# A change to a kernel

A Trainium2 kernel in raw Bass. Each change is traced through the code before it is run; then its result is given, and at the end why.

## The inputs

From the reference program:

~~~python
kernel_name = 'mk_vit_tower_d2_tok_img1024_r4_e839d7'
~~~

The reference program's inputs, by name, type and shape:

~~~text
x: float32 [16, 3, 96, 96]
L0_tok_ln1_w: float32 [768]
L0_tok_ln1_b: float32 [768]
L0_tok_lin_w: float32 [768, 256]
L0_tok_lin_b: float32 [256]
L0_tok_ln2_w: float32 [256]
L0_tok_ln2_b: float32 [256]
L0_tok_pos_embedding: float32 [1, 37, 256]
L0_tok_cls_token: float32 [1, 1, 256]
L0_attn_Wq: float32 [256, 256]
L0_attn_bq: float32 [256]
L0_attn_Wkv: float32 [32, 256]
L0_attn_bkv: float32 [32]
L0_attn_Wo: float32 [256, 256]
L0_attn_bo: float32 [256]
L0_ffn_gate_w: float32 [256, 8]
L0_ffn_gate_bias: float32 [8]
L0_ffn_w_gate: float32 [8, 256, 128]
L0_ffn_w_up: float32 [8, 256, 128]
L0_ffn_w_down: float32 [8, 128, 256]
L0_ffn_sw_gate: float32 [256, 256]
L0_ffn_sw_up: float32 [256, 256]
L0_ffn_sw_down: float32 [256, 256]
L1_attn_Wq: float32 [256, 256]
L1_attn_bq: float32 [256]
L1_attn_Wk: float32 [256, 256]
L1_attn_Wv: float32 [256, 256]
L1_attn_bv: float32 [256]
L1_attn_Wo: float32 [256, 256]
L1_attn_bo: float32 [256]
L1_attn_lna_w: float32 [256]
L1_attn_lnc_w: float32 [16]
L1_attn_lnd_w: float32 [16]
L1_attn_Wlq: float32 [16, 16]
L1_attn_blq: float32 [16]
L1_attn_Wlk: float32 [16, 16]
L1_attn_blk: float32 [16]
L1_attn_Wlv: float32 [16, 16]
L1_attn_blv: float32 [16]
L1_attn_temp: float32 []
L1_attn_threshold: float32 []
L1_attn_factor: float32 []
L1_ffn_w_gate: float32 [768, 256]
L1_ffn_w_up: float32 [768, 256]
L1_ffn_w_down: float32 [256, 768]
~~~

## The kernel

This version passes the check below. Parts that the changes do not touch are left out, as marked.

~~~python
from contextlib import ExitStack
import concourse.bass as bass
from concourse import mybir
F32 = mybir.dt.float32
ALU = mybir.AluOpType
ACT = mybir.ActivationFunctionType
AX = mybir.AxisListType
P = 128
B = 16
NG = 6
T = NG * NG + 1
PS = 16
NC = 3
D = 256
KD = D // P
HD = 16
NH = 8
NT = B * T
TT = 5
LAST = NT - (TT - 1) * P
NP = TT * P
CB = B // 2
CH = CB * T
KW = NH * T
G3 = 3 * T
# ... lines 26 to 51 left out
KSCALE = HD ** -0.25
# ... lines 53 to 55 left out
N_ATTN_W = 6 + 1 + 6 + 1
def fills():
    f = []
    for t in range(TT):
        f.append((("ad", t), "act"))
# ... lines 61 to 92 stand in the diff
    f.append((("lgT",), "act"))
    for e in range(NX + 1):
        if e < NX:
            for c in range(2):
                f.append((("g", e, c), "act"))
                f.append((("u", e, c), "dve"))
        if 1 <= e <= NE or e == NX:
            for i in range(3):
                f.append((("d", min(e - 1, NE), i), "dve"))
    f.extend((("fw", n), "dve" if n % 2 else "act") for n in range(9))
    for i in range(3):
        f.append((("xT", 2, i), "dve" if i == 1 else "act"))
    us = range(2)
    f.extend((("nc", "q", 1, u), "dve") for u in us)
    f.extend((("nc", "k", 1, u), "act") for u in us)
    f.extend((("vt", u), "dve") for u in us)
    f.extend((("nv", 1, u), "act") for u in us)
    f.extend((("nc", "k", 2, u), "act") for u in us)
    f.extend((("vr", 0, j), "dve") for j in range(2))
    f.extend((("nv", 2, u), "act") for u in us)
    for a in (1, 2, 3):
        f.append((("fS", a, 0), "dve"))
        f.append((("fV", a), "act"))
        f.append((("fS", a, 1), "dve"))
        if a == 1:
            f.extend((("vr", 0, j), "dve") for j in range(2, 4))
            f.extend((("vr", 1, j), "dve") for j in range(4))
        else:
            f.extend((("out", a - 1, u), "act") for u in us)
        f.extend((("fPT", a, u), "act") for u in us)
        if a == 1:
            f.append((("nc", "k", 3, 0), "act"))
        if a == 3:
            f.append((("df",), "dve"))
        f.extend((("O", a, u), "dve") for u in us)
        if a == 1:
            f.append((("nc", "k", 3, 1), "act"))
        f.extend((("OT", a, u), "dve") for u in us)
        if a < 3:
            f.extend((("nc", "q", a + 1, u), "dve") for u in us)
        if a == 1:
            f.extend((("nv", 3, u), "act") for u in us)
    f.extend((("out", 3, u), "dve") for u in us)
    for i in range(3):
        f.append((("wo", 1, i), "dve"))
    for i in range(3):
        f.append((("xT", 3, i), "dve" if i == 1 else "act"))
    f.extend((("ga", o, c), "act") for o in range(FC) for c in range(2))
    for c in range(len(UC)):
        f.append((("up", c), "act"))
        if c == 0:
            f.append((("mx", 1), "dve"))
    f.extend((("mx", n), "dve") for n in (2, 3, 4))
# ... lines 146 to 155 left out
OWN, TWICE, THRICE = (2, 6, 9)
INTO_Q = (7, 10)
KEY_POWER = (1, 5, 8)
def build(nc, i, out):
    with ExitStack() as ctx:
        def sb(name, *shape):
            return ctx.enter_context(nc.sbuf_tensor(name, list(shape), F32))
        def sem(name):
            return ctx.enter_context(nc.semaphore(name))
# ... lines 165 to 199 left out
        raw = {n: cut(small, KD * D).rearrange("p (o i) -> p o i", o=KD) for n in ("q0", "o0")}
# ... lines 201 to 208 left out
        xT = sb("xT", P, KD, NP)
        att = sb("att", P, KD * NP)
        attT = att[:, :].rearrange("p (k t) -> p k t", k=KD)
        wT = {n: sb("wT_" + n, P, KD, D) for n in raw}
        composed = {"q": wT["q1"], 1: wT["k1"], 2: k_two, 3: k_three}
        wkvT = sb("wkvT", P, KD, 2, HD)
# ... lines 215 to 219 left out
        bq8 = sb("bq8", 2 * NH, NH, HD)
        bqh = sb("bqh", P, 2 * NH)
        bv_row = sb("bv_row", P, HD)
        vb = sb("vb", G3, 6, HD)
# ... lines 224 to 261 left out
        ident = sb("ident", P, P)
        ones = sb("ones", P, P)
        head_of = sb("head_of", P, NH)
        slot_of = sb("slot_of", G3, 3)
        mean_m = sb("mean_m", P, NH, HD)
        rep_i = sb("rep_i", HD, NH, HD)
        rep_c = sb("rep_c", HD, NH, HD)
# ... lines 269 to 274 left out
        wl = sb("wl", HD, 3, HD)
        wl8 = sb("wl8", HD, 3, NH, HD)
        blr = sb("blr", HD, 3)
        wlT = sb("wlT", P, 11, P)
        bl = sb("bl", P, 4)
        cst = sb("cst", P, 16)
# ... lines 281 to 285 left out
        c_bq1, c_bv1, c_lna = cols[:, 14:16], cols[:, 16:18], cols[:, 18:20]
        c_bk0 = cols[:, 20:21]
        c_lnc, c_lnd, c_temp, c_thr, c_fac = (cols[:, n:n + 1] for n in range(22, 27))
        c_hbq1 = cols[:, 28:30]
        q_w = sb("q_w", P, 3)
        k_w = sb("k_w", P, 3, NH)
# ... lines 292 to 300 left out
        first = sb("first", T, 2)
# ... lines 302 to 320 left out
        (patch_w_in, cols_in, attn_w_in, rows_in, pos_in, moe_in, ffn_in, out_stored) = (
            sem(n) for n in ("patch_w_in", "cols_in", "attn_w_in", "rows_in", "pos_in", "moe_in", "ffn_in",
# ... lines 323 to 329 left out
        values_in = sem("values_in")
# ... lines 331 to 353 left out
        wl8_ready = sem("wl8_ready")
# ... lines 355 to 362 left out
        silu_scaled = sem("silu_scaled")
        silu_on_grid = sem("silu_on_grid")
# ... lines 365 to 370 stand in the diff
            who, nth = NTH[key]
            eng.wait_ge(emptied_by[who], nth)
        def bank_of(key):
            return banks[FILL[key] % 8]
        def take(eng, key):
            filled(eng, key)
            return bank_of(key)
# ... lines 378 to 383 left out
        def _(sp):
# ... lines 385 to 395 left out
            for col, name in ((c_bq1, "L1_attn_bq"), (c_bv1, "L1_attn_bv"), (c_lna, "L1_attn_lna_w")):
# ... lines 397 to 399 left out
            sp.dma_start(bv_row[:, :], kv[HD:2 * HD].partition_broadcast(P)).then_inc(cols_in, 16)
            for col, v in ((c_bk0, kv[0:HD]), (c_lnc, i["L1_attn_lnc_w"]), (c_lnd, i["L1_attn_lnd_w"])):
                sp.dma_start(col, v.unsqueeze(0).to_broadcast([NH, HD]).unsqueeze(2)).then_inc(cols_in, 16)
# ... lines 403 to 408 left out
            for k in range(KD):
                rows = slice(k * P, (k + 1) * P)
                sp.dma_start(w_eg[:, k, :, :], i["L0_ffn_w_gate"][:, rows, :].rearrange("e p i -> p e i")).then_inc(moe_in, 16)
                sp.dma_start(w_eu[:, k, :, :], i["L0_ffn_w_up"][:, rows, :].rearrange("e p i -> p e i")).then_inc(moe_in, 16)
# ... lines 413 to 415 left out
            filled(sp, ("cst",))
            for n, name in enumerate(("w_gate", "w_up")):
                sp.dma_start(fraw[n].rearrange("p (o i) -> p o i", o=FC),
                             i["L1_ffn_" + name].rearrange("(o p) i -> p o i", p=P)).then_inc(ffn_in, 16)
            sp.dma_start(fraw[2].rearrange("p (o i) -> p o i", o=KD),
                         i["L1_ffn_w_down"].rearrange("(o p) i -> p o i", p=P)).then_inc(ffn_in, 16)
# ... lines 422 to 428 left out
        def _(pool):
            links = [0]
            def link(ins):
                links[0] += 1
                ins.then_inc(pool_chain, 1)
                pool.wait_ge(pool_chain, links[0])
# ... lines 435 to 477 left out
            pool.wait_ge(values_in, 1)
# ... lines 479 to 492 left out
            pool.wait_ge(scales_in_use, 1)
# ... lines 494 to 500 left out
            def spread(a, u, heads_):
                keys = keys_n[:, u, 0:CF].rearrange("p (m k) -> p m k", m=B)
                for n in heads_:
                    ins = pool.tensor_scalar(fkeys[a - 1][:, u, :, n, :], keys, k_w[:, a - 1, n:n + 1], 1.0, ALU.mult, ALU.mult)
# ... lines 505 to 519 left out
        def _(act):
            links = [0]
            def link(ins):
                links[0] += 1
                ins.then_inc(act_chain, 1)
                act.wait_ge(act_chain, links[0])
            def empty(ins):
                ins.then_inc(emptied_by["act"], 1)
# ... lines 528 to 530 left out
            for name, arg in (("q0", "L0_attn_Wq"), ("o0", "L0_attn_Wo"), ("q1", "L1_attn_Wq"),
                              ("k1", "L1_attn_Wk"), ("v1", "L1_attn_Wv"), ("o1", "L1_attn_Wo")):
                act.dma_start(raw[name], i[arg].rearrange("(o p) i -> p o i", p=P)).then_inc(attn_w_in, 16)
            act.dma_start(raw_kv[0:2 * HD, :], i["L0_attn_Wkv"]).then_inc(attn_w_in, 16)
            for n, name in enumerate(("lq", "lk", "lv")):
                act.dma_start(wl[:, n, :], i["L1_attn_W" + name]).then_inc(attn_w_in, 16)
                act.dma_start(blr[:, n:n + 1], i["L1_attn_b" + name].unsqueeze(1), allow_slow_non_contiguous=True).then_inc(attn_w_in, 16)
            act.dma_start(gate_w[:, :, :], i["L0_ffn_gate_w"].rearrange("(k p) e -> p k e", p=P)).then_inc(attn_w_in, 16)
            roots = [0]
            def inverse_root(rows, cols, scale=1.0, bias=eps_c):
                roots[0] += 1
                act.wait_ge(var_ready, roots[0])
                link(act.activation(var[0:rows, cols], mv[0:rows, cols, 1], ACT.Ln, scale=scale, bias=bias[0:rows, 0:1]))
                act.activation(rstd[0:rows, cols], var[0:rows, cols], ACT.Exp, scale=-0.5).then_inc(rstd_ready, 1)
            def root_of_tiles(j):
                inverse_root(P if j < 2 else LAST, slice(2 * j, min(2 * j + 2, TT)))
# ... lines 547 to 549 left out
            for t in range(TT):
                n = P if t < TT - 1 else LAST
                b = take(act, ("ad", t))
                empty(act.copy(addend[0:n, t, :], b[0:n, 0:D + 1]))
            act.wait_ge(cols_in, 16 * N_COLS)
            for g in range(2):
                for k in range(1, 6, 2):
# ... lines 557 to 572 stand in the diff
                    tiles = 2 if j < 2 else 1
                    for k in range(KD):
                        dst = xT[:, k, 2 * j * P:(2 * j + tiles) * P].rearrange("p (t c) -> p t c", c=P)
                        src = b[:, 0:tiles * D].rearrange("p (t k c) -> p t k c", k=KD, c=P)[:, :, k, :]
                        if scales is None:
                            ins = act.copy(dst, src)
                        else:
# ... lines 580 to 585 stand in the diff
                if g == 1:
                    emptied(act, ("bq",))
                    act.wait_ge(attn_cleared, 1)
                for x in range(min(3, 2 * NH - 3 * g)):
                    n = 3 * g + x
                    ins = act.activation(qT_bth[:, n], b[:, x * 4 * T:(x + 1) * 4 * T].rearrange("p (b t) -> p b t", b=4),
                                         ACT.Identity, bias=bqh[:, n:n + 1])
                empty(ins)
            def exps(u, j):
                emptied(act, ("S", u, j))
                v = probs[:, u, :, 2 * j:2 * j + 2, :]
                act.activation(v, v, ACT.Exp).then_inc(exp_done, 1)
            def probs_turned(u, t):
                b = take(act, ("PT", u, t))
                n = min(P, R - t * P)
                empty(act.copy(probsT[u][:, :, t * P:t * P + n], b[0:G3, 0:3 * P].rearrange("p (g r) -> p g r", g=3)[:, :, 0:n]))
            def heads_out(u, g):
                b = take(act, ("PV", u, g))
# ... lines 604 to 615 stand in the diff
                act.copy(cst[:, 6:10], b[:, 6:10])
                act.activation(cst[:, 11:13], b[:, 11:13], ACT.Identity, bias=bl[:, 1:2])
                act.copy(cst[:, 10:11], bl[:, 1:2])
# ... lines 619 to 635 stand in the diff
                heads_out(0, g)
            for t in range(0, RT, 2):
# ... lines 638 to 640 left out
            def weight_turned(n):
                w, j = n // 3, n % 3
                b = take(act, ("fw", n))
                if w < 2:
# ... lines 645 to 651 stand in the diff
                empty(act.copy(logits[:, c * NP // 2:(c + 1) * NP // 2], b[0:NE, 0:NP // 2]))
            b = take(act, ("lgT",))
# ... lines 654 to 667 left out
            act.wait_ge(scales_in_use, 1)
# ... lines 669 to 677 left out
            def keys_root(a, u):
                b = take(act, ("nv", a, u))
# ... lines 680 to 683 left out
                emptied(act, ("nv", a, u))
# ... lines 685 to 797 left out
        def _(dve):
            links = [0]
            def link(ins):
                links[0] += 1
                ins.then_inc(dve_chain, 1)
                dve.wait_ge(dve_chain, links[0])
# ... lines 804 to 809 left out
            def empty(ins):
                ins.then_inc(emptied_by["dve"], 1)
# ... lines 812 to 814 left out
            def variance_given(ins, between=None):
                roots[0] += 1
                ins.then_inc(var_ready, 1)
                if between:
                    between()
                dve.wait_ge(rstd_ready, roots[0])
            def make_table():
# ... lines 822 to 827 left out
                dve.tensor_copy(table[:, D:D + 1], first[:, 1:2])
                link(dve.scalar_tensor_tensor(out=table[:, 0:D], in0=r_ln2b[0:T, :], scalar=first[:, 1:2],
                                              in1=table[:, 0:D], op0=ALU.mult, op1=ALU.add))
                dve.tensor_copy(first[:, 0:1], ident[0:T, 0:1]).then_inc(table_ready, 1)
# ... lines 832 to 835 left out
            def layer_norm(n, stats, between=None, each=None):
# ... lines 837 to 841 left out
                variance_given(ins, between)
# ... lines 843 to 861 left out
            variance_given(ins, make_table)
# ... lines 863 to 870 left out
            dve.tensor_scalar(mean_m[:, :, :], head_of[:, :].unsqueeze(2).to_broadcast([P, NH, HD]), 1.0 / HD, None, ALU.mult)
            id16 = ident[0:HD, 0:HD].unsqueeze(1).to_broadcast([HD, NH, HD])
            dve.tensor_scalar(rep_i[:, :, :], id16, 0.0, None, ALU.add)
            dve.tensor_scalar(rep_c[:, :, :], id16, -1.0 / HD, None, ALU.add)
            dve.wait_ge(cols_in, 16 * N_COLS)
            for n in range(3):
                ins = dve.tensor_scalar(temps[:, 0, n:n + 1], c_temp, 0.005 * n, None, ALU.add)
            link(ins)
# ... lines 879 to 884 stand in the diff
                    empty(dve.tensor_scalar(patch_columns(k, g), patches_turned(b),
                                            c_ln1w[:, k:k + 1], c_ln1b[:, k:k + 1], ALU.mult, ALU.add))
            dve.wait_ge(rows_in, 16 * 5)
# ... lines 888 to 893 stand in the diff
                cs = slice(ts.start, ts.stop)
                v = h[0:n, cs, :]
                empty(dve.tensor_tensor(v, b[0:n, 0:len(ts) * D].rearrange("p (t n) -> p t n", t=len(ts)),
                                        r_lin[0:n, :].unsqueeze(1).to_broadcast([n, len(ts), D]), ALU.add))
                emptied(dve, ("y", j))
                for t in ts:
                    ins = dve.bn_stats(st[0:n, t, :], h[0:n, t, :])
# ... lines 901 to 907 stand in the diff
                    ins = dve.tensor_scalar(h[0:n, t, :], h[0:n, t, :], mv[0:n, t, 0:1], masked[0:n, t:t + 1],
                                            ALU.subtract, ALU.mult)
                link(ins)
                link(dve.tensor_tensor(v, v, r_ln2w[0:n, :].unsqueeze(1).to_broadcast([n, len(ts), D]), ALU.mult))
# ... lines 912 to 926 stand in the diff
            link(dve.tensor_tensor(temps[:, 0, :], temps[:, 0, :], temps[:, 1, :], ALU.mult))
# ... lines 928 to 935 stand in the diff
            def add_projection(n):
                dve.wait_ge(xn_ready, TT * (1 if n == 0 else 3))
                dve.tensor_tensor(h[:, 0:TT - 1, :], h[:, 0:TT - 1, :],
                                  r_bo[n][:, :].unsqueeze(1).to_broadcast([P, TT - 1, D]), ALU.add)
# ... lines 940 to 951 left out
            def scores(u, j):
                b = take(dve, ("S", u, j))[:, 0:RT * 2 * T].rearrange("p (t s k) -> p t s k", t=RT, s=2)
                link(dve.tensor_reduce(row_max[:, u, j], b, AX.X, ALU.max))
                empty(dve.tensor_tensor(probs[:, u, :, 2 * j:2 * j + 2, :], b,
                                        row_max[:, u, j].unsqueeze(3).to_broadcast([P, RT, 2, T]), ALU.subtract))
            def row_sums(u, j):
                dve.wait_ge(exp_done, 4 * u + j + 1)
                link(dve.tensor_reduce(row_sum[:, u, j], probs[:, u, :, 2 * j:2 * j + 2, :], AX.X, ALU.add))
                dve.reciprocal(row_sum[:, u, j], row_sum[:, u, j]).then_inc(sums_ready, 1)
            def probs_turned(u, t):
                b = take(dve, ("PT", u, t))
                n = min(P, R - t * P)
                empty(dve.tensor_copy(probsT[u][:, :, t * P:t * P + n],
                                      b[0:G3, 0:3 * P].rearrange("p (g r) -> p g r", g=3)[:, :, 0:n]))
# ... lines 966 to 968 left out
            emptied(dve, ("bq",))
            for g in range(0, 6, 2):
                b = take(dve, ("q0", g))
# ... lines 972 to 997 stand in the diff
            def dequantise(w, step):
                v = fraw[w].rearrange("p (n k) -> p n k", k=BLK)
# ... lines 1000 to 1005 stand in the diff
                    link(dve.reciprocal(bi[:, w, :], bs[:, w, :]))
                elif step == 2:
# ... lines 1008 to 1021 left out
            def top2(values, rank, n):
                other = values.unsqueeze(2).to_broadcast([P, TT, n, n])
                own = values.unsqueeze(3).to_broadcast([P, TT, n, n])
# ... lines 1025 to 1027 left out
                link(dve.tensor_tensor(gb, gb, low[:, 0:n, 0:n].unsqueeze(1).to_broadcast([P, TT, n, n]), ALU.mult))
# ... lines 1029 to 1031 left out
            link(dve.tensor_tensor(sfc, sc[:, :, :], r_gb[:, :].unsqueeze(1).to_broadcast([P, TT, NE]), ALU.add))
# ... lines 1033 to 1035 left out
            link(dve.tensor_tensor(tmp.rearrange("p t (g j) -> p t g j", j=2), pair,
                                   grk.unsqueeze(3).to_broadcast([P, TT, 4, 2]), ALU.mult))
# ... lines 1038 to 1042 left out
            link(dve.tensor_tensor(route[:, :, :], route[:, :, :], den.unsqueeze(2).to_broadcast([P, TT, NE]), ALU.mult))
# ... lines 1044 to 1051 left out
            def add_expert(e):
                for j in range(3):
# ... lines 1054 to 1064 left out
                            ins = dve.tensor_tensor(v, src, v, ALU.add)
                    empty(ins)
                    if e == NE:
# ... lines 1068 to 1074 stand in the diff
                if 1 <= e <= NE or e == NX:
                    stats = add_expert(min(e - 1, NE))
                for w, step in DEQUANTISE[e]:
# ... lines 1078 to 1089 left out
            b = take(dve, ("xT", 2, 1))
            for k in range(KD):
                ins = dve.tensor_scalar(xT[:, k, 2 * P:4 * P].rearrange("p (t c) -> p t c", c=P),
# ... lines 1093 to 1099 left out
            def queries(a, u):
                b = take(dve, ("nc", "q", a, u))
                if a == 1:
                    dst = queries_n[:, u, TF:].rearrange("p (f b t) -> p f b t", f=KD, t=2 * TF)[:, :, :, 0:TF]
                    empty(dve.tensor_tensor(dst, b[:, 0:CF].rearrange("p (f b t) -> p f b t", f=KD, t=TF),
                                            c_q1.unsqueeze(2).unsqueeze(3).to_broadcast([P, KD, CB, TF]), ALU.add))
# ... lines 1106 to 1110 left out
            def keys_over_heads(a, u):
                lo = POOL_HEADS[a - 1]
                dve.tensor_tensor(fkeys[a - 1][:, u, :, lo:NH, :],
                                  keys_n[:, u, 0:CF].rearrange("p (m k) -> p m k", m=B).unsqueeze(2).to_broadcast([P, B, NH - lo, TF]),
                                  k_w[:, a - 1, lo:NH].unsqueeze(1).unsqueeze(3).to_broadcast([P, B, NH - lo, TF]),
                                  ALU.mult).then_inc(fkeys_spread_dve, 1)
            def values_spread(u, j):
                b = take(dve, ("vr", u, j))
                empty(dve.tensor_tensor(fvalsT[:, u, 4 * j:4 * j + 4, :].rearrange("p m (h d) -> p m h d", h=NH),
                                        b[:, :].rearrange("p (m h d) -> p m h d", m=4, h=NH),
                                        head_of[:, :].unsqueeze(1).unsqueeze(3).to_broadcast([P, 4, NH, HD]), ALU.mult))
# ... lines 1122 to 1355 left out
        def _(pe):
            at_fill = [0]
            def fill(key):
                n = FILL[key]
                assert n == at_fill[0], key
                at_fill[0] += 1
                if n >= 8:
                    emptied(pe, FILLS[n - 8][0])
                return banks[n % 8]
            def full(ins):
                ins.then_inc(bank_filled, 1)
            def keep_awake(b, n):
                for _ in range(n):
                    pe.matmul(b[:, 0:P], ones[:, :], ident[:, :], start=True, stop=True)
            def product(out_, pairs):
                for n, (a_, b_) in enumerate(pairs):
                    ins = pe.matmul(out_, a_, b_, start=(n == 0), stop=(n == len(pairs) - 1))
                return ins
            pe.wait_ge(consts_ready, N_CONSTS)
            sel = rsd_all[0:T, 0:NT]
            for t in range(TT):
                rows = P if t < TT - 1 else LAST
# ... lines 1378 to 1381 left out
                full(product(b[0:rows, 0:D + 1], [(sel[:, t * P:t * P + rows], table)]))
            pp = patches[0:96, :].rearrange("p (w k n) -> p w k n", w=NG, k=6)
            for g in range(2):
                for k in range(6):
# ... lines 1386 to 1390 left out
                        if g:
                            pe.wait_ge(patches_ready_pool, 1)
# ... lines 1393 to 1398 stand in the diff
                for k in range(6):
                    emptied(pe, ("xp", k, 1))
                for t in range(2 * j, min(2 * j + 2, TT)):
# ... lines 1402 to 1435 stand in the diff
                    if j == 0:
                        keep_awake(b, awake)
                    for t in range(2 * j, min(2 * j + 2, TT)):
                        pe.wait_ge(xn_ready, (ready - 1) * TT + t + 1)
                        for k in range(KD):
                            at_ = (t % 2) * D + k * P
                            ins = pe.transpose(b[:, at_:at_ + P], xn[:, t, k * P:(k + 1) * P], ident[:, :])
                    if (n, j) == (3, 2):
                        pe.wait_ge(mx_ready, 1)
                        ins = pe.transpose(b[:, D:D + P], mx[:, 0:1].to_broadcast([P, P]), ident[:, :])
                    full(ins)
            def columns(key, w, cols_):
# ... lines 1448 to 1454 stand in the diff
            def by_quadrant(b, at_, w, m=2 * HD):
                for k in range(KD):
                    for j in range(4):
                        ins = pe.matmul(b[32 * j:32 * j + m, at_:at_ + 4 * T].rearrange("p (u c) -> p u c", u=2),
# ... lines 1459 to 1462 left out
            full(by_quadrant(b, 0, lambda k: wkvT[:, k, :, :].rearrange("p n d -> p (n d)")))
            for g in range(6):
                b = fill(("q0", g))
                for x in range(min(3, 2 * NH - 3 * g)):
                    n = 3 * g + x
# ... lines 1468 to 1481 stand in the diff
                    for s in range(2):
                        for j in range(4):
                            rows = slice(32 * j, 32 * j + HD)
                            row = (2 * u + s) * R + t * P
                            ins = pe.matmul(bs_[j][:, (2 * t + s) * T:(2 * t + s + 1) * T],
                                            qT[rows, row:row + P],
                                            kT[rows, u, s * T:(s + 1) * T], start=True, stop=True)
                            if (t, s) == (RT - 1, 1):
                                full(ins)
            def probs_turned(u):
# ... lines 1492 to 1494 left out
                for t in range(RT):
                    b = fill(("PT", u, t))
                    for g in range(3):
                        ins = pe.transpose(b[0:G3, g * P:(g + 1) * P],
                                           probs[:, u, t, 3 * g:3 * g + 3, :].rearrange("p s k -> p (s k)"), ident[:, :])
                    full(ins)
            def attention_values(u):
# ... lines 1502 to 1505 left out
                for x in range(2):
                    b = fill(("PV", u, x))
                    for m in range(4):
                        g, s = divmod(4 * x + m, 3)
                        for h_ in range(2):
                            for q in range(4):
                                at_ = (2 * q + h_) * T
                                ins = pe.matmul(b[32 * q:32 * q + 32, m * 2 * T:(m + 1) * 2 * T].rearrange("p (i t) -> p i t", i=2),
                                                vals[0:G3, 3 * u + g, s, h_, :], by_half[:, g, :, at_:at_ + T],
                                                start=(h_ == 0), stop=(h_ == 1))
                    full(ins)
            def project(n, w, js=range(3)):
                for j in js:
                    b = fill(("wo", n, j))
                    for t in range(2 * j, min(2 * j + 2, TT)):
                        rows = P if t < TT - 1 else LAST
                        ins = product(b[0:rows, (t % 2) * D:(t % 2 + 1) * D],
                                      [(attT[:, k, t * P:t * P + rows], w[:, k, :]) for k in range(KD)])
                    full(ins)
            emptied(pe, ("k0",))
            for g in range(6):
# ... lines 1527 to 1561 stand in the diff
            for x in range(2):
                emptied(pe, ("PV", 0, x))
            project(0, wT["o0"], (0,))
# ... lines 1565 to 1567 left out
            project(0, wT["o0"], (1, 2))
            def weight_turned(n):
# ... lines 1570 to 1572 left out
                for x in range(2):
                    for o in range(2):
                        if w < 2:
                            src = fraw[w][:, (2 * j + o) * D + x * P:(2 * j + o) * D + (x + 1) * P]
                        else:
# ... lines 1578 to 1584 stand in the diff
                full(product(b[0:NE, 0:NP // 2], [(gate_w[:, k, :], xT[:, k, c * NP // 2:(c + 1) * NP // 2]) for k in range(KD)]))
            b = fill(("lgT",))
            for c in range(2):
                emptied(pe, ("lg", c))
            for t in range(TT):
                ins = pe.transpose(b[:, t * NE:(t + 1) * NE], logits[:, t * P:(t + 1) * P], ident[0:NE, 0:NE])
            full(ins)
            pe.wait_ge(moe_in, 16 * 8)
            def down(e):
                parts = [(e % 3, w_ed[:, e, :])] if e < NE else [(e % 3, w_sd[:, 0, :]), ((e + 1) % 3, w_sd[:, 1, :])]
                emptied(pe, ("u", e if e < NE else e + 1, 1))
                for j in range(3):
                    b = fill(("d", e, j))
                    for t in range(2 * j, min(2 * j + 2, TT)):
                        rows = P if t < TT - 1 else LAST
                        ins = product(b[0:rows, (t % 2) * D:(t % 2 + 1) * D],
                                      [(hid[:, s_, t * P:t * P + rows], w) for s_, w in parts])
# ... lines 1602 to 1617 left out
            turn(2, 3)
            for j in range(3):
                emptied(pe, ("xT", 2, j))
            us = range(2)
            xf = xT[:, :, 0:NT].rearrange("p k (b t) -> p k b t", t=T)
            def projection(key, w):
                u = key[-1]
                b = fill(key)
                for f in range(KD):
                    ins = product(b[:, f * P:(f + 1) * P].rearrange("p (b t) -> p b t", t=TF),
                                  [(w[:, k, f * P:(f + 1) * P], xf[:, k, u * CB:(u + 1) * CB, 0:TF]) for k in range(KD)])
                full(ins)
            def variance(a, u):
                emptied(pe, ("nc", "k", a, u))
                b = fill(("nv", a, u))
                full(product(b[:, 0:CF], [(mean_m.rearrange("p h d -> p (h d)"), sqr[:, KEYS[a, u] % NR, :])]))
            def values_by_key(u, js):
                for j in js:
# ... lines 1636 to 1638 left out
                    rows = slice(32 * j, 32 * j + 32)
# ... lines 1640 to 1654 left out
            def query_variance(a):
                b = fill(("fV", a))
                for u in us:
                    pe.wait_ge(q_squared, 2 * (a - 1) + u + 1)
                    for n in range(2):
                        at_ = 32 * 4 * n
# ... lines 1661 to 1751 left out
            for c, (lo, hi) in enumerate(UC):
                b = fill(("up", c))
                at_ = lo
# ... lines 1755 to 1765 left out
            for t in range(TT):
                rows = P if t < TT - 1 else LAST
# ... lines 1768 to 1796 left out
~~~

## The check

Each version is built for the chip and then run in the instruction-level simulator with its race detector on. The run must end, and the outputs must be finite and agree with the reference within bounds. A version can fail by a data race, a semaphore race, a deadlock, NaN or inf, wrong values, a read of memory that it has not written, or a refusal by the build. The simulator fills memory that was never written with NaN and refuses most reads of bytes that still belong to an earlier tile. The race detector takes semaphore waits and drains, with what follows from them, as order. Queue order serves between TensorE's matmuls and transposes, except in the row-tile case below; on another engine it does not order a compute instruction's write after an earlier compute instruction's read, whatever the distance. It also counts as data races, when nothing orders them, two engines on one PSUM bank and 32-partition quadrant, reads included; two matmuls from different row tiles of one tiling mode into one bank and quadrant; and two Pool instructions in which different Q7 cores both read or both write the same 16 partitions, the cores being counted from each operand's start partition. A wait on an engine's compute instruction covers its earlier compute instructions. Most reads of SBUF or PSUM bytes last written under another tensor's name are refused, padding included.

## Change 1, to the kernel above

~~~diff
--- before.py
+++ after.py
@@ -61,32 +61,35 @@
     for g in range(2):
         for k in range(6):
             f.append((("xp", k, g), "act" if k % 2 else "dve"))
-    for i in range(3):
-        f.append((("y", i), "dve"))
-    for n in ("q0", "o0", "v1", "o1"):
-        f.append((("wT", n), "act"))
-    f.append((("wkvT",), "act"))
+    f.append((("y", 0), "dve"))
     f.append((("wl",), "dve"))
     f.append((("wn",), "dve"))
     f.append((("bl",), "dve"))
     f.append((("bq",), "act"))
+    for i in range(1, 3):
+        f.append((("y", i), "dve"))
+    f.append((("wT", "q0"), "act"))
+    f.append((("wkvT",), "act"))
+    f.extend((("pw", n), "act") for n in range(2))
+    f.extend((("wc", n), "act") for n in ("q", 1))
     for i in range(3):
         f.append((("xT", 0, i), "act"))
     f.append((("k0",), "dve"))
     for g in range(6):
         f.append((("q0", g), "act" if g % 2 else "dve"))
-    f.append((("v0",), "dve"))
     for u in range(2):
         f.extend((("S", u, j), "dve") for j in range(4))
-    f.extend((("pw", n), "act") for n in range(2))
-    f.extend((("wc", n), "act") for n in ("q", 1, 2, 3))
-    f.append((("cst",), "act"))
+    f.append((("v0",), "dve"))
+    f.append((("wT", "o0"), "act"))
     for u in range(2):
         f.extend((("PT", u, t), "act" if u == 0 or t % 2 == 0 else "dve") for t in range(RT))
         if u:
             f.append((("wo", 0, 0), "dve"))
         f.extend((("PV", u, g), "act") for g in range(2))
     f.extend((("wo", 0, j), "dve") for j in range(1, 3))
+    f.extend((("wT", n), "act") for n in ("v1", "o1"))
+    f.extend((("wc", n), "act") for n in (2, 3))
+    f.append((("cst",), "act"))
     for i in range(3):
         f.append((("xT", 1, i), "act"))
     f.extend((("lg", c), "act") for c in range(2))
@@ -365,6 +368,7 @@
         o_ready = sem("o_ready")
         df_ready = sem("df_ready")
         scales_in_use = sem("scales_in_use")
+        q_bias_ready = sem("q_bias_ready")
         def filled(eng, key):
             eng.wait_ge(bank_filled, FILL[key] + 1)
         def emptied(eng, key):
@@ -557,16 +561,25 @@
                     b = take(act, ("xp", k, g))
                     empty(act.activation(patch_columns(k, g), patches_turned(b),
                                          ACT.Identity, scale=c_ln1w[:, k:k + 1], bias=c_ln1b[:, k:k + 1]))
-            for j in range(2):
-                root_of_tiles(j)
-            for n in ("q0", "o0", "v1", "o1"):
+            def attn_weight(n):
                 b = take(act, ("wT", n))
                 empty(act.copy(wT[n].rearrange("p k o -> p (k o)"), b[:, :]))
+            def powers(n):
+                b = take(act, ("pw", n))
+                empty(act.copy(wlT[:, 5 + 3 * n:8 + 3 * n, :].rearrange("p m n -> p (m n)"), b[:, 0:3 * P]))
+            def composed_weights(n):
+                b = take(act, ("wc", n))
+                empty(act.mul(composed[n].rearrange("p k o -> p (k o)"), b[:, :], KSCALE))
+            root_of_tiles(0)
+            b = take(act, ("bq",))
+            empty(act.copy(bqh[:, :], b[:, 0:2 * NH]))
+            root_of_tiles(1)
+            attn_weight("q0")
             b = take(act, ("wkvT",))
             empty(act.copy(wkvT.rearrange("p k n d -> p (k n d)"), b[:, 0:4 * HD]))
             root_of_tiles(2)
-            b = take(act, ("bq",))
-            empty(act.copy(bqh[:, :], b[:, 0:2 * NH]))
+            for n in range(2):
+                powers(n)
             def turned(n, scales=None, js=range(3)):
                 for j in js:
                     b = take(act, ("xT", n, j))
@@ -580,6 +593,8 @@
                             ins = act.mul(dst, src, scales[:, k:k + 1])
                     empty(ins)
             inverse_root(P, slice(0, TT))
+            for n in ("q", 1):
+                composed_weights(n)
             turned(0)
             for g in range(1, 6, 2):
                 b = take(act, ("q0", g))
@@ -604,12 +619,6 @@
                 m = CB * u + 4 * g
                 empty(act.copy(attT[:, :, m * T:(m + 4) * T].rearrange("p i (b t) -> p b i t", t=T),
                                b[:, 0:8 * T].rearrange("p (b i t) -> p b i t", b=4, i=2)))
-            def powers(n):
-                b = take(act, ("pw", n))
-                empty(act.copy(wlT[:, 5 + 3 * n:8 + 3 * n, :].rearrange("p m n -> p (m n)"), b[:, 0:3 * P]))
-            def composed_weights(n):
-                b = take(act, ("wc", n))
-                empty(act.mul(composed[n].rearrange("p k o -> p (k o)"), b[:, :], KSCALE))
             def constants():
                 b = take(act, ("cst",))
                 act.activation(cst[:, 0:6], b[:, 0:6], ACT.Identity, bias=bl[:, 2:3])
@@ -619,17 +628,9 @@
                 empty(act.activation(cst[:, 13:15], b[:, 13:15], ACT.Identity, bias=bl[:, 0:1]))
             for j in range(4):
                 exps(0, j)
-            powers(0)
-            exps(1, 0)
-            powers(1)
-            exps(1, 1)
-            composed_weights("q")
-            exps(1, 2)
-            composed_weights(1)
-            exps(1, 3)
-            for n in (2, 3):
-                composed_weights(n)
-            constants()
+            attn_weight("o0")
+            for j in range(4):
+                exps(1, j)
             for t in range(RT):
                 probs_turned(0, t)
             for g in range(2):
@@ -645,7 +646,12 @@
                     empty(act.copy(fT[w][:, :, j * D:(j + 1) * D], b[:, :].rearrange("p (k o) -> p k o", k=KD)))
                 else:
                     empty(act.copy(fT[2][:, 2 * j:2 * j + 2, :], b[:, :].rearrange("p (c o) -> p c o", c=2)))
+            attn_weight("v1")
+            attn_weight("o1")
+            composed_weights(2)
             inverse_root(P, slice(0, TT))
+            composed_weights(3)
+            constants()
             turned(1)
             for c in range(2):
                 b = take(act, ("lg", c))
@@ -879,6 +885,7 @@
             dve.tensor_scalar(temps[:, 1, :], temps[:, 0, :], 0.0, None, ALU.is_gt)
             link(dve.tensor_scalar(temps[:, 2, :], temps[:, 0, :], 1.0, None, ALU.not_equal))
             dve.tensor_scalar(temps[:, 3, :], temps[:, 0, :], 1e-37, None, ALU.max).then_inc(temps_ready, 1)
+            dve.tensor_scalar(c_hbq1, c_bq1, KSCALE, None, ALU.mult).then_inc(q_bias_ready, 1)
             for g in range(2):
                 for k in range(0, 6, 2):
                     b = take(dve, ("xp", k, g))
@@ -888,6 +895,16 @@
             dve.wait_ge(attn_w_in, 16 * N_ATTN_W)
             dve.tensor_copy(bq8[:, :, :], bq16[:, :].unsqueeze(1).to_broadcast([2 * NH, NH, HD]))
             dve.tensor_copy(wl8[:, :, :, :], wl[:, :, :].unsqueeze(2).to_broadcast([HD, 3, NH, HD])).then_inc(wl8_ready, 1)
+            def small_matrices():
+                b = take(dve, ("wl",))
+                empty(dve.tensor_tensor(wlT[:, 0:4, :].rearrange("p m (h d) -> p m h d", h=NH),
+                                        b[:, :].rearrange("p (m h d) -> p m h d", m=4, h=NH),
+                                        head_of[:, :].unsqueeze(1).unsqueeze(3).to_broadcast([P, 4, NH, HD]), ALU.mult))
+                b = take(dve, ("wn",))
+                empty(dve.tensor_tensor(wlT[:, 4, :].rearrange("p (h d) -> p h d", h=NH), b[:, 0:P].rearrange("p (h d) -> p h d", h=NH),
+                                        head_of[:, :].unsqueeze(2).to_broadcast([P, NH, HD]), ALU.mult))
+                b = take(dve, ("bl",))
+                empty(dve.tensor_copy(bl[:, :], b[:, 0:4]))
             for j in range(3):
                 b = take(dve, ("y", j))
                 n, ts = (P if j < 2 else LAST), tiles_of(j)
@@ -901,7 +918,7 @@
                 link(ins)
                 for t in ts:
                     ins = dve.bn_aggr(mv[0:n, t, :], st[0:n, t, :])
-                variance_given(ins)
+                variance_given(ins, small_matrices if j == 1 else None)
                 emptied(dve, ("ad", ts[-1]))
                 link(dve.tensor_tensor(masked[0:n, cs], rstd[0:n, cs], addend[0:n, cs, D], ALU.mult))
                 for t in ts:
@@ -912,15 +929,6 @@
                 link(dve.tensor_tensor(v, v, addend[0:n, cs, 0:D], ALU.add))
                 stats = statistics(ts)
             layer_norm(2, stats)
-            b = take(dve, ("wl",))
-            empty(dve.tensor_tensor(wlT[:, 0:4, :].rearrange("p m (h d) -> p m h d", h=NH),
-                                    b[:, :].rearrange("p (m h d) -> p m h d", m=4, h=NH),
-                                    head_of[:, :].unsqueeze(1).unsqueeze(3).to_broadcast([P, 4, NH, HD]), ALU.mult))
-            b = take(dve, ("wn",))
-            empty(dve.tensor_tensor(wlT[:, 4, :].rearrange("p (h d) -> p h d", h=NH), b[:, 0:P].rearrange("p (h d) -> p h d", h=NH),
-                                    head_of[:, :].unsqueeze(2).to_broadcast([P, NH, HD]), ALU.mult))
-            b = take(dve, ("bl",))
-            empty(dve.tensor_copy(bl[:, :], b[:, 0:4]))
             dve.wait_ge(temps_rooted, 1)
             link(dve.tensor_scalar(temps[:, 0, :], temps[:, 0, :], -1.0, None, ALU.add))
             link(dve.tensor_tensor(temps[:, 1, :], temps[:, 1, :], temps[:, 2, :], ALU.mult))
@@ -928,8 +936,8 @@
             link(dve.tensor_scalar(q_w[:, :], temps[:, 0, :], 1.0, c_lnc, ALU.add, ALU.mult))
             link(dve.tensor_scalar(q_w[:, :], q_w[:, :], c_lnd, SM, ALU.mult, ALU.mult))
             for a in range(3):
-                dve.tensor_scalar(k_w[:, a, :], head_of[:, :], q_w[:, a:a + 1], None, ALU.mult)
-            dve.tensor_scalar(c_hbq1, c_bq1, KSCALE, None, ALU.mult).then_inc(scales_in_use, 1)
+                ins = dve.tensor_scalar(k_w[:, a, :], head_of[:, :], q_w[:, a:a + 1], None, ALU.mult)
+            ins.then_inc(scales_in_use, 1)
             link(dve.tensor_reduce(image_rows16[:, :, :], ident.rearrange("p (j s k) -> p s k j", j=4, s=2), AX.X, ALU.add))
             dve.tensor_copy(image_rows[:, :, :, :],
                             image_rows16[:, :, :].unsqueeze(2).to_broadcast([P, 2, NH, TF])).then_inc(image_rows_ready, 1)
@@ -972,26 +980,24 @@
                 ns = slice(3 * g, 3 * g + 3)
                 empty(dve.tensor_tensor(qT_bth[:, ns], b[:, 0:12 * T].rearrange("p (n b t) -> p n b t", n=3, b=4),
                                         bqh[:, ns].unsqueeze(2).unsqueeze(3).to_broadcast([P, 3, 4, T]), ALU.add))
-            b = take(dve, ("v0",))[:, 0:6 * HD].rearrange("p (u g d) -> p u g d", u=2, g=3)
-            bv = bv_row[:, :].unsqueeze(1).unsqueeze(1)
-            v = vb.rearrange("p (u g) d -> p u g d", u=2)
-            link(dve.memset(vb[64:G3, :, :], 0.0))
-            link(dve.tensor_tensor(v[:, :, 0:2, :], b[0:G3, :, 0:2, :], bv[0:G3].to_broadcast([G3, 2, 2, HD]), ALU.add))
-            ins = dve.tensor_tensor(v[0:2 * T, :, 2, :], b[0:2 * T, :, 2, :],
-                                    bv_row[0:2 * T, :].unsqueeze(1).to_broadcast([2 * T, 2, HD]), ALU.add)
-            empty(ins)
-            dve.tensor_copy(first[:, 0:1], ident[0:T, 0:1]).then_inc(values_in, 1)
-            scores(0, 0)
-            scores(0, 1)
-            scores(0, 2)
-            row_sums(0, 0)
-            scores(0, 3)
-            for j in range(3):
-                row_sums(0, j + 1)
+            def values():
+                b = take(dve, ("v0",))[:, 0:6 * HD].rearrange("p (u g d) -> p u g d", u=2, g=3)
+                bv = bv_row[:, :].unsqueeze(1).unsqueeze(1)
+                v = vb.rearrange("p (u g) d -> p u g d", u=2)
+                link(dve.memset(vb[64:G3, :, :], 0.0))
+                link(dve.tensor_tensor(v[:, :, 0:2, :], b[0:G3, :, 0:2, :], bv[0:G3].to_broadcast([G3, 2, 2, HD]), ALU.add))
+                ins = dve.tensor_tensor(v[0:2 * T, :, 2, :], b[0:2 * T, :, 2, :],
+                                        bv_row[0:2 * T, :].unsqueeze(1).to_broadcast([2 * T, 2, HD]), ALU.add)
+                empty(ins)
+                dve.tensor_copy(first[:, 0:1], ident[0:T, 0:1]).then_inc(values_in, 1)
+            for j in range(4):
+                scores(0, j)
+            for j in range(4):
+                row_sums(0, j)
+            for j in range(4):
                 scores(1, j)
-            row_sums(1, 0)
-            scores(1, 3)
-            for j in range(1, 4):
+            values()
+            for j in range(4):
                 row_sums(1, j)
             for t in range(1, RT, 2):
                 probs_turned(1, t)
@@ -1000,6 +1006,7 @@
                 s_ = bs[:, w, :].unsqueeze(2).to_broadcast([P, FC * NB, BLK])
                 i_ = bi[:, w, :].unsqueeze(2).to_broadcast([P, FC * NB, BLK])
                 if step == 0:
+                    dve.wait_ge(ffn_in, 48)
                     link(dve.tensor_reduce(bs[:, w, :], v, AX.X, ALU.max, apply_absolute_value=True))
                 elif step == 1:
                     link(dve.tensor_scalar(bs[:, w, :], bs[:, w, :], 1.0 / QWT, TINY, ALU.mult, ALU.max))
@@ -1068,7 +1075,6 @@
                         emptied(dve, ("d", e, j))
                         ins = statistics(tiles_of(j))
                 return ins
-            dve.wait_ge(ffn_in, 48)
             for e in range(NX + 1):
                 if e < NX:
                     hidden(e)
@@ -1393,6 +1399,24 @@
                     for w in range(3):
                         ins = pe.transpose(b[:, 96 * w:96 * w + 96], pp[:, 3 * g + w, k, :], ident[0:96, 0:96])
                     full(ins)
+            def small_matrices():
+                ci = rep_i.rearrange("p h d -> p (h d)")
+                cc_ = rep_c.rearrange("p h d -> p (h d)")
+                mats = ((0, cc_), (1, cc_), (2, ci))
+                pe.wait_ge(wl8_ready, 1)
+                w8 = [wl8[:, n, :, :].rearrange("p h d -> p (h d)") for n in range(3)]
+                b = fill(("wl",))
+                for m, (n, c_) in enumerate(mats):
+                    product(b[:, m * P:(m + 1) * P], [(w8[n], c_)])
+                full(product(b[:, 3 * P:4 * P], [(ci, w8[1])]))
+                b = fill(("wn",))
+                full(product(b[:, 0:P], [(ci, w8[2])]))
+                b = fill(("bl",))
+                for m, (n, c_) in enumerate((*mats, (1, ci))):
+                    ins = product(b[:, m:m + 1], [(c_, blr[:, n:n + 1])])
+                full(ins)
+                b = fill(("bq",))
+                full(product(b[:, 0:2 * NH], [(bq8.rearrange("p n d -> p (n d)"), ident[0:2 * NH, 0:2 * NH])]))
             pe.wait_ge(patch_w_in, 16 * NC)
             for j in range(3):
                 b = fill(("y", j))
@@ -1402,34 +1426,38 @@
                     rows = P if t < TT - 1 else LAST
                     ins = product(b[0:rows, (t % 2) * D:(t % 2 + 1) * D], [(patT[:, k, t * P:t * P + rows], lin_w[:, k, :]) for k in range(6)])
                 full(ins)
-            pe.wait_ge(attn_w_in, 16 * N_ATTN_W)
-            for n in ("q0", "o0", "v1", "o1"):
+                if j == 0:
+                    pe.wait_ge(attn_w_in, 16 * N_ATTN_W)
+                    small_matrices()
+            def attn_weight(n):
                 b = fill(("wT", n))
                 for k in range(KD):
                     for o in range(KD):
                         ins = pe.transpose(b[:, k * D + o * P:k * D + (o + 1) * P], raw[n][:, o, k * P:(k + 1) * P], ident[:, :])
                 full(ins)
+            attn_weight("q0")
             b = fill(("wkvT",))
             for k in range(KD):
                 ins = pe.transpose(b[:, 2 * HD * k:2 * HD * (k + 1)], raw_kv[0:2 * HD, k * P:(k + 1) * P], ident[0:2 * HD, 0:2 * HD])
             full(ins)
-            ci = rep_i.rearrange("p h d -> p (h d)")
-            cc_ = rep_c.rearrange("p h d -> p (h d)")
-            mats = ((0, cc_), (1, cc_), (2, ci))
-            pe.wait_ge(wl8_ready, 1)
-            w8 = [wl8[:, n, :, :].rearrange("p h d -> p (h d)") for n in range(3)]
-            b = fill(("wl",))
-            for m, (n, c_) in enumerate(mats):
-                product(b[:, m * P:(m + 1) * P], [(w8[n], c_)])
-            full(product(b[:, 3 * P:4 * P], [(ci, w8[1])]))
-            b = fill(("wn",))
-            full(product(b[:, 0:P], [(ci, w8[2])]))
-            b = fill(("bl",))
-            for m, (n, c_) in enumerate((*mats, (1, ci))):
-                ins = product(b[:, m:m + 1], [(c_, blr[:, n:n + 1])])
-            full(ins)
-            b = fill(("bq",))
-            full(product(b[:, 0:2 * NH], [(bq8.rearrange("p n d -> p (n d)"), ident[0:2 * NH, 0:2 * NH])]))
+            q_, k_, v_, nk, nv = range(5)
+            emptied(pe, ("bl",))
+            for n in range(2):
+                if n:
+                    emptied(pe, ("pw", 0))
+                b = fill(("pw", n))
+                for m, (left, right) in enumerate(((nk, KEY_POWER[n]), (nv, (OWN, TWICE)[n]), (nv, (q_, INTO_Q[0])[n]))):
+                    ins = product(b[:, m * P:(m + 1) * P], [(wlT[:, left, :], wlT[:, right, :])])
+                full(ins)
+            def composed_weights(n, name, m):
+                b = fill(("wc", n))
+                for k in range(KD):
+                    for o in range(KD):
+                        ins = product(b[:, k * D + o * P:k * D + (o + 1) * P],
+                                      [(raw[name][:, o, k * P:(k + 1) * P], wlT[:, m, :])])
+                full(ins)
+            composed_weights("q", "q1", q_)
+            composed_weights(1, "k1", KEY_POWER[0])
             def turn(n, ready, awake=0):
                 for j in range(3):
                     b = fill(("xT", n, j))
@@ -1448,7 +1476,7 @@
                 b = fill(key)
                 n = cols_.stop - cols_.start
                 full(product(b[:, 0:n], [(w(k), xT[:, k, cols_]) for k in range(KD)]))
-            turn(0, 1, awake=6)
+            turn(0, 1, awake=2)
             emptied(pe, ("wkvT",))
             emptied(pe, ("xT", 0, 2))
             xq = xT[:, :, 0:NT].rearrange("p k (u c) -> p k u c", u=2)
@@ -1468,14 +1496,15 @@
                     m = min(2 * HD, D - n * HD)
                     ins = by_quadrant(b, x * 4 * T, lambda k: wT["q0"][:, k, n * HD:n * HD + m], m)
                 full(ins)
-            b = fill(("v0",))
-            for u in range(2):
-                for g in range(3):
-                    rows = (3 if g < 2 else 2) * T
-                    at_ = CH * u + G3 * g
-                    ins = product(b[0:rows, (3 * u + g) * HD:(3 * u + g + 1) * HD],
-                                  [(xT[:, k, at_:at_ + rows], wkvT[:, k, 1, :]) for k in range(KD)])
-            full(ins)
+            def values_of_tokens():
+                b = fill(("v0",))
+                for u in range(2):
+                    for g in range(3):
+                        rows = (3 if g < 2 else 2) * T
+                        at_ = CH * u + G3 * g
+                        ins = product(b[0:rows, (3 * u + g) * HD:(3 * u + g + 1) * HD],
+                                      [(xT[:, k, at_:at_ + rows], wkvT[:, k, 1, :]) for k in range(KD)])
+                full(ins)
             def attention_scores(u):
                 bs_ = [fill(("S", u, j)) for j in range(4)]
                 for t in range(RT):
@@ -1527,35 +1556,8 @@
                 emptied(pe, ("q0", g))
             for u in range(2):
                 attention_scores(u)
-            q_, k_, v_, nk, nv = range(5)
-            emptied(pe, ("wn",))
-            for n in range(2):
-                if n:
-                    emptied(pe, ("pw", 0))
-                b = fill(("pw", n))
-                for m, (left, right) in enumerate(((nk, KEY_POWER[n]), (nv, (OWN, TWICE)[n]), (nv, (q_, INTO_Q[0])[n]))):
-                    ins = product(b[:, m * P:(m + 1) * P], [(wlT[:, left, :], wlT[:, right, :])])
-                full(ins)
-            for n, name, m in (("q", "q1", q_), (1, "k1", KEY_POWER[0]), (2, "k1", KEY_POWER[1]), (3, "k1", KEY_POWER[2])):
-                if n == 3:
-                    emptied(pe, ("pw", 1))
-                b = fill(("wc", n))
-                for k in range(KD):
-                    for o in range(KD):
-                        ins = product(b[:, k * D + o * P:k * D + (o + 1) * P],
-                                      [(raw[name][:, o, k * P:(k + 1) * P], wlT[:, m, :])])
-                full(ins)
-            pe.wait_ge(scales_in_use, 1)
-            blk, blv = bl[:, 3:4], bl[:, 2:3].to_broadcast([P, KD])
-            b = fill(("cst",))
-            product(b[:, 0:2], [(wlT[:, OWN, :], c_bv1)])
-            product(b[:, 2:4], [(wlT[:, TWICE, :], c_bv1), (wlT[:, OWN, :], blv)])
-            product(b[:, 4:6], [(wlT[:, THRICE, :], c_bv1), (wlT[:, TWICE, :], blv), (wlT[:, OWN, :], blv)])
-            product(b[:, 6:8], [(wlT[:, INTO_Q[0], :], c_bv1), (wlT[:, q_, :], blv)])
-            product(b[:, 8:10], [(wlT[:, INTO_Q[1], :], c_bv1), (wlT[:, INTO_Q[0], :], blv), (wlT[:, q_, :], blv)])
-            product(b[:, 11:12], [(wlT[:, KEY_POWER[0], :], blk)])
-            product(b[:, 12:13], [(wlT[:, KEY_POWER[0], :], blk), (wlT[:, KEY_POWER[1], :], blk)])
-            full(product(b[:, 13:15], [(wlT[:, q_, :], c_hbq1)]))
+            values_of_tokens()
+            attn_weight("o0")
             probs_turned(0)
             attention_values(0)
             probs_turned(1)
@@ -1578,7 +1580,23 @@
                             src = fraw[w][:, o * FI + (2 * j + x) * P:o * FI + (2 * j + x + 1) * P]
                         ins = pe.transpose(b[:, x * D + o * P:x * D + (o + 1) * P], src, ident[:, :])
                 full(ins)
-            turn(1, 2, awake=6)
+            attn_weight("v1")
+            attn_weight("o1")
+            composed_weights(2, "k1", KEY_POWER[1])
+            emptied(pe, ("pw", 1))
+            composed_weights(3, "k1", KEY_POWER[2])
+            pe.wait_ge(q_bias_ready, 1)
+            blk, blv = bl[:, 3:4], bl[:, 2:3].to_broadcast([P, KD])
+            b = fill(("cst",))
+            product(b[:, 0:2], [(wlT[:, OWN, :], c_bv1)])
+            product(b[:, 2:4], [(wlT[:, TWICE, :], c_bv1), (wlT[:, OWN, :], blv)])
+            product(b[:, 4:6], [(wlT[:, THRICE, :], c_bv1), (wlT[:, TWICE, :], blv), (wlT[:, OWN, :], blv)])
+            product(b[:, 6:8], [(wlT[:, INTO_Q[0], :], c_bv1), (wlT[:, q_, :], blv)])
+            product(b[:, 8:10], [(wlT[:, INTO_Q[1], :], c_bv1), (wlT[:, INTO_Q[0], :], blv), (wlT[:, q_, :], blv)])
+            product(b[:, 11:12], [(wlT[:, KEY_POWER[0], :], blk)])
+            product(b[:, 12:13], [(wlT[:, KEY_POWER[0], :], blk), (wlT[:, KEY_POWER[1], :], blk)])
+            full(product(b[:, 13:15], [(wlT[:, q_, :], c_hbq1)]))
+            turn(1, 2)
             for c in range(2):
                 emptied(pe, ("xT", 1, 1 + c))
                 b = fill(("lg", c))
~~~

### Trace

**Step 1, the hunks in order.**
- `fills()`: y0 stands alone, then wl, wn, bl, bq, then y1, y2, wT q0, wkvT, pw, wc q and 1, xT 0. v0 and wT o0 follow S. wT v1/o1, wc 2/3 and cst precede xT 1. This changes bank indices and counts.
- New semaphore `q_bias_ready`.
- ACT: helpers `attn_weight`, `powers` and `composed_weights` move up; bq goes between roots 0 and 1; pw, wc and wT copies move; `constants()` moves before `turned(1)`.
- DVE: `c_hbq1` is written earlier and increments `q_bias_ready`. A `small_matrices` helper holds wl, wn, bl and is passed as `between` when `j == 1`. `scales_in_use` moves to the last `k_w` write. `values()` comes after the scores of u=1. The `ffn_in` wait moves into `dequantise`.
- PE: `small_matrices` runs after y0; wT, pw, wc, v0 and cst move; `awake` falls to 2 and then to 0.

**Step 2, numbering the fills.** ad is 0 to 4. xp takes 5 to 16. Then y0=17, wl=18, wn=19, bl=20, bq=21, y1=22, y2=23, wT q0=24, wkvT=25, pw=26,27, wc q=28, wc 1=29, xT 0=30..32, k0=33, q0=34..39, S=40..47, v0=48, wT o0=49. The PT, PV and wo fills follow, then wT v1, wT o1, wc 2, wc 3, cst, xT 1.

PE must match, by `assert n == at_fill[0], key`. Its order is y0, then `if j == 0: ... small_matrices()` giving wl, wn, bl, bq, then y1, y2, q0, wkvT, pw 0, pw 1, wc q, wc 1, `turn(0, 1, awake=2)`. Later come `values_of_tokens()` and `attn_weight("o0")` before `probs_turned(0)`, and v1, o1, 2, 3, cst before `turn(1, 2)`. Every printed fill agrees, so no assert stops the build there.

**Step 3, ACT's order of emptying.** `emptied` waits for a count: `eng.wait_ge(emptied_by[who], nth)`. Each consumer must therefore empty in list order. ACT's list reads bq, wT q0, wkvT, pw 0, pw 1, wc q, wc 1, xT 0. The code reads root 0, bq, root 1, q0, wkvT, root 2, powers, `inverse_root`, composed q and 1, `turned(0)`. These agree. After the attention: v1, o1, wc 2, wc 3, cst, xT 1 on both sides. ACT closes.

**Step 4, DVE's order of emptying.** The list entries tagged "dve" are six xp (k = 0, 2, 4 for two g), which make counts 1 to 6. Then y0=7, wl=8, wn=9, bl=10, y1=11, y2=12. The lines that build `NTH` are left out; its use against one counting semaphore per engine shows a position among that engine's fills.

The code, by hand. xp leaves the count at 6.
- j=0: `take(dve, ("y", 0))` waits for `bank_filled` 18. `empty(dve.tensor_tensor(v, ...))` brings the count to 7. `emptied(dve, ("y", 0))` asks for 7 and is met. Then bn_stats, bn_aggr and `variance_given(ins, small_matrices if j == 1 else None)`, where `between` is None. wl, wn and bl are not touched.
- j=1: `take(dve, ("y", 1))` waits for `bank_filled` 23. PE reaches it, as step 5 tests. The `empty` brings the count to 8. Next is `emptied(dve, ("y", j))`, which asks for 11.

Who could raise the count from 8 to 11? Only DVE runs `ins.then_inc(emptied_by["dve"], 1)`, and its next three are wl, wn and bl. Those lie in `small_matrices`, called in `variance_given` further down this same trip. DVE is an in-order queue and waits there with the count at 8. The wait can never be met.

**Step 5, does PE bring DVE that far?** PE fill 17 needs fill 9 (xp k=4, g=0, DVE) emptied. wl=18 needs fill 10 and `wl8_ready`, which DVE gives before its y loop. `attn_w_in` comes from DMAs that wait for nothing printed. Fill 19 needs 11, 20 needs 12, 21 needs 13, 22 needs 14, all xp fills that are emptied before y0. So y1 fills, and DVE does reach the wait for 11.

**Step 6, the others.** PE goes on to y2 (fill 23 needs 15), q0 (24 needs 16) and wkvT (25 needs y0, count 7, met). Then `emptied(pe, ("bl",))` asks for 10 against 8, so PE stops. ACT takes bq and then `root_of_tiles(1)`, which waits for `var_ready`; DVE's j=1 bn_aggr never gives it, so ACT stops too. No engine can free DVE.

**Step 7, could a race or bad read be met before that?** PE's `small_matrices` reads `wl8`, `bq8`, `rep_i` and `rep_c`. `wl8_ready` rides on the DVE copy after `bq8`, and the wait covers DVE's earlier writes, the rep matrices among them. `blr` and `raw` arrive under `attn_w_in`, waited for on the line before. The wl and bl fills sit in banks 2 and 4, y1 in bank 6, and each reuse waits for its earlier consumer. ACT's `bqh` copy from bank 5 waits for fill 21. Nothing is unordered here.

**Step 8, the new bias write.** `c_hbq1` is scaled from `c_bq1` after `dve.wait_ge(cols_in, 16 * N_COLS)`, so its source has landed. PE's cst product waits for `q_bias_ready`. That closes, though the run never gets to it.

**Step 9, remaining moves.** pw 0 reads wlT 0 to 4. Those are covered once wn is emptied, and the wait for bl was meant to imply it. wc 3 waits for pw 1, which holds KEY_POWER[2] = 8. On DVE, v0 follows S in list and code alike. `dequantise` now waits for 48 at every step 0, a wait that repeats harmlessly. None of these adds an earlier fault.

**Step 10, weighing.** One fault is found, certain on every schedule: PE and the fill list place wl, wn, bl between y0 and y1, while DVE handles them after y1 has been emptied and after a self-wait for count 11. The forecast is a hang with DVE at 8 of 11, PE at 8 of 10 and ACT at `var_ready`. The one reservation is the unseen construction of `NTH`.

Verdict before the run: it deadlocks (chance of passing: 3 in 100).

### Result

The version deadlocked.

~~~text
DeadlockException: Deadlock detected!
simulate(): machine quiescent with 36 timeline(s) still parked — deadlock:
  core 0 I-147: parked on SemWait { wait: SyncWait { sync_type: semaphore, id: 123, ant_name: Some("values_in"), wait_mode: sem_ge_imm, wait_value: Some(1), wait_reg: None }, receive_overhead_ns: 35 }
  core 0 I-1819: parked on SemWait { wait: SyncWait { sync_type: semaphore, id: 102, ant_name: Some("dve_emptied"), wait_mode: sem_ge_imm, wait_value: Some(10), wait_reg: None }, receive_overhead_ns: 12 }
  core 0 I-278: parked on SemWait { wait: SyncWait { sync_type: semaphore, id: 118, ant_name: Some("var_ready"), wait_mode: sem_ge_imm, wait_value: Some(3), wait_reg: None }, receive_overhead_ns: 8 }
[cut]
~~~

## Trying a fix

Step 4 found this fault. The message shows I-1819 (PE) at dve_emptied 10 for bl, I-278 (ACT) at var_ready 3, root 1; DVE's wait for 11 is likely cut. The three DVE takes must precede y1, so `between` belongs to j=0.

~~~diff
--- before.py
+++ after.py
@@ -919,5 +919,5 @@
                 for t in ts:
                     ins = dve.bn_aggr(mv[0:n, t, :], st[0:n, t, :])
-                variance_given(ins, small_matrices if j == 1 else None)
+                variance_given(ins, small_matrices if j == 0 else None)
                 emptied(dve, ("ad", ts[-1]))
                 link(dve.tensor_tensor(masked[0:n, cs], rstd[0:n, cs], addend[0:n, cs, D], ALU.mult))
~~~

DVE now empties y0, wl, wn, bl, y1 as counts 7 to 11, the order of `fills()` and PE. Fills 18 to 20 need only xp fills 10 to 12, and root 0 runs on ACT before bq, so no cycle forms. The remaining risk lies in what the hang hid: the later transposes from `raw`, the later `("cst",)` fill on which SP waits, and storage shared in left-out lines. The printed orders agree there. Chance of passing: 83 in 100.

The patched version failed with a data race.

~~~text
RaceCondition: Single-core race (core 0)
READ(small) without proper synchronization with prior op WRITE(small) which is Pool instruction #34, but this READ is only synchronized with Pool instructions through #32.
Prior Instruction I-144 :  PL Memset out=[dt.float32@small_set:[[6912, 128], [1, 1152]]] mode=Const constant=0  update:S[attn_cleared]++1
Current Instruction I-2112 :  PE Matmult wait:S[dve_emptied]>=18 out=[dt.float32@bank1_set:[[512, 128], [1, 128]]] in=[dt.float32@ident_set:[[128, 128], [1, 128]], dt.float32@small_set+512:[[6912, 128], [1, 128]]] start_tensor_calc=True stop_tensor_calc=True is_transpose=True tile_size=(128, 128) tile_position=(0, 0) 
~~~

### A second try, on top of the first

The first fault is gone; one that it hid now shows. PE's I-2112 transposes `small` from offset 512 under dve_emptied 18. By count that is S(0, 1), which frees fill 41 for fill 49, so the read is `raw["o0"]`. Pool's I-144 has cleared elements 0 to 1151 of `small`, over q0 and o0, and raised attn_cleared. ACT needs attn_cleared at q0 group 1, before the scores, so the clear cannot wait for the moved read. The change's wT o0 after v0 set this off. Its Pool wait is left out; it likely rests on wkvT or a nearby later fill, since q0 raised no report. A repair must read o0 before the clear: beside q0, before wkvT, in list, ACT and PE. A later clear would close a cycle through ACT.

~~~diff
--- before.py
+++ after.py
@@ -69,5 +69,5 @@
     for i in range(1, 3):
         f.append((("y", i), "dve"))
-    f.append((("wT", "q0"), "act"))
+    f.extend((("wT", n), "act") for n in ("q0", "o0"))
     f.append((("wkvT",), "act"))
     f.extend((("pw", n), "act") for n in range(2))
@@ -81,5 +81,4 @@
         f.extend((("S", u, j), "dve") for j in range(4))
     f.append((("v0",), "dve"))
-    f.append((("wT", "o0"), "act"))
     for u in range(2):
         f.extend((("PT", u, t), "act" if u == 0 or t % 2 == 0 else "dve") for t in range(RT))
@@ -576,4 +575,5 @@
             root_of_tiles(1)
             attn_weight("q0")
+            attn_weight("o0")
             b = take(act, ("wkvT",))
             empty(act.copy(wkvT.rearrange("p k n d -> p (k n d)"), b[:, 0:4 * HD]))
@@ -629,5 +629,4 @@
             for j in range(4):
                 exps(0, j)
-            attn_weight("o0")
             for j in range(4):
                 exps(1, j)
@@ -1437,4 +1436,5 @@
                 full(ins)
             attn_weight("q0")
+            attn_weight("o0")
             b = fill(("wkvT",))
             for k in range(KD):
@@ -1558,5 +1558,4 @@
                 attention_scores(u)
             values_of_tokens()
-            attn_weight("o0")
             probs_turned(0)
             attention_values(0)
~~~

Fill o0 becomes 25 and waits for y0; wkvT to v0 each move up by one, to 26 to 49, and PT starts at 50 as before. List, PE and ACT agree, and no fill waits for a later one. A Pool wait on wkvT or later now covers both reads of `small`. The risk is that v1 and o1, also read later, share storage in left-out lines; their raw tiles are not cut in the printed `small` line. Chance of passing: 77 in 100.

The patched version passed the check.

The last run confirms both repairs; the patched version was not run on a chip. It cures the faults, giving up only the late o0 turn and the wl, wn, bl work beside y1's root. The Pool wait on wkvT is a guess at left-out lines. "The clear cannot wait" and "A later clear would close a cycle" do not follow: PE's read comes after ACT's `act.wait_ge(attn_cleared, 1)` by way of `emptied(pe, ("q0", g))`, yet the message orders it with Pool only "through #32". An increment other than that of I-144 (#34) therefore meets this wait. Whether anything else needs the clear that early rests on left-out lines. "Need only xp fills 10 to 12" leaves out `wl8_ready` and `attn_w_in`.

## Why change 1 failed

`emptied` compares one counter per engine with a place in the fill list, so each consumer has to empty its banks in list order; a wait for a count that only later instructions of the same in-order queue can raise is never met. Before the change all three y fills stood ahead of wl, wn and bl, in the list and in the Vector code alike.

The second fault has another rule: when storage is used again, every read of the old contents needs an order before the new write. `raw["o0"]` shares `small` with what Pool clears. Until the change o0 was turned right after q0 and ahead of wkvT, likely before what Pool waits for. The count that PE waits for before a fill guards the bank that PE writes, not the operand that PE reads.

A chip would hang too on the first fault (not run): the Trainium skill, under "Debugging Trainium Hangs", names unsatisfiable semaphore waits as a cause.

The trace in hindsight. The forecast of a deadlock was right, and step 4 decided it. Step 6 predicted PE stopped at 10 and ACT at `var_ready`, and both waits are printed. Steps 4 and 10 rested on the left-out construction of `NTH`; the printed value 10 for bl supports that reading. The count of 8 is not printed, but follows from the code.

Step 10 found one fault where there were two: step 9 closed the remaining moves without asking what happens to the storage of `raw["o0"]` before its later read. The hang hid that race until the first try. The moves of v1, o1, `q_bias_ready` and the `ffn_in` wait stay in the patched version, which passed.

To carry over. When entries move in a fill list whose waits compare one counter per consumer, replay that consumer's empties in code order against the list, and check every self-wait for increments that stand below it. For each read that moves later, also check who writes that storage next and what orders the write after the read.
